# A change to a kernel

A Trainium2 kernel in raw Bass for eight cores. Each change is traced through the code before it is run; then its result is given, and at the end why.

## The inputs

From the reference program:

~~~python
kernel_name = 'mk_sandwich_d1_jaxref_2048_296977'
def setup_inputs(seed: int = 0):
    np.random.seed(seed)
    _w = jnp.asarray
    def _L0_attn_setup():
        import jax, jax.numpy as jnp
        import numpy as np
        D_MODEL = 2048
        NUM_HEADS = 16
        D_HEAD = D_MODEL // NUM_HEADS
        SCALE = 1.0 / np.sqrt(D_HEAD)
        key = jax.random.key(seed)
        ks = jax.random.split(key, 5)
        B, S = (4, 2048)
        qkv = jax.random.normal(ks[0], (B, S, D_MODEL), dtype=jnp.float32)
        in_proj = jax.random.normal(ks[1], (3 * D_MODEL, D_MODEL), dtype=jnp.float32) * (1.0 / np.sqrt(D_MODEL))
        in_proj_bias = jnp.zeros((3 * D_MODEL,), dtype=jnp.float32)
        out_w = jax.random.normal(ks[2], (D_MODEL, D_MODEL), dtype=jnp.float32) * (1.0 / np.sqrt(D_MODEL))
        out_b = jnp.zeros((D_MODEL,), dtype=jnp.float32)
        alibi_slopes = (2.0 ** (-jnp.linspace(1.0, 8.0, NUM_HEADS))).astype(jnp.float32)
        return {'qkv': qkv, 'in_proj': in_proj, 'in_proj_bias': in_proj_bias, 'out_w': out_w, 'out_b': out_b, 'alibi_slopes': alibi_slopes}
    _L0_attn_in = _L0_attn_setup()
    def _L0_ffn_setup():
        import jax, jax.numpy as jnp
        import numpy as np
        EPS = 1e-08
        def _quantize(w):
            gamma = jnp.mean(jnp.abs(w))
            return jnp.clip(jnp.round(w / (gamma + EPS)), -1.0, 1.0)
        def _bitlinear(x, w):
            return jnp.matmul(x, _quantize(w).T)
        key = jax.random.key(seed)
        k1, k2, k3, k4 = jax.random.split(key, 4)
        d, h = (2048, 5632)
        x = jax.random.normal(k1, (4, 2048, d), dtype=jnp.float32)
        w1 = jax.random.normal(k2, (h, d), dtype=jnp.float32)
        w2 = jax.random.normal(k3, (h, d), dtype=jnp.float32)
        w3 = jax.random.normal(k4, (d, h), dtype=jnp.float32)
        return {'x': x, 'w1': w1, 'w2': w2, 'w3': w3}
    _L0_ffn_in = _L0_ffn_setup()
    _d = {
        "L0_attn_qkv": _L0_attn_in["qkv"],
        "L0_attn_in_proj": _L0_attn_in["in_proj"],
        "L0_attn_in_proj_bias": _L0_attn_in["in_proj_bias"],
        "L0_attn_out_w": _L0_attn_in["out_w"],
        "L0_attn_out_b": _L0_attn_in["out_b"],
        "L0_attn_alibi_slopes": _L0_attn_in["alibi_slopes"],
        "L0_ffn_w1": _L0_ffn_in["w1"],
        "L0_ffn_w2": _L0_ffn_in["w2"],
        "L0_ffn_w3": _L0_ffn_in["w3"],
    }
    _x0 = _d["L0_attn_qkv"]
    _d["L0_attn_qkv"] = jax.random.normal(jax.random.fold_in(jax.random.key(seed), 1), (8, 4096, 2048), dtype=_x0.dtype)
    del _x0
    return _d
~~~

## The kernel

This version passes the check below. Parts that the changes do not touch are left out, as marked.

~~~python
import contextlib
import numpy as np
import ml_dtypes
import concourse.bass as bass
import concourse.mybir as mybir
from concourse.bass_utils import run_bass_kernel_spmd
F32 = mybir.dt.float32
BF16 = mybir.dt.bfloat16
F8 = mybir.dt.float8e4
AF = mybir.ActivationFunctionType
ALU = mybir.AluOpType
AX = mybir.AxisListType
D = 2048
T = 4096
H = 16
FF = 5632
NF = FF // 128
NTT = T // 128
# ... lines 19 to 22 left out
CLAMP = 1e-10
NE_FF = FF * D
# ... lines 25 to 37 stand in the diff
class Plan:
    def __init__(self):
# ... lines 40 to 45 left out
        self.first = []
# ... lines 47 to 72 left out
    def stream(self):
# ... lines 74 to 79 stand in the diff
                self.slots.append(("mm", len(self.units) - 1, part))
        def proj(b):
            self.seg["O", b] = len(self.slots)
# ... lines 83 to 88 stand in the diff
                for half in range(2):
                    self.slots.append(("tr", b, t, half))
# ... lines 91 to 95 left out
        def down(b, cs):
            self.seg["D", b, cs[0]] = len(self.slots)
# ... lines 98 to 104 stand in the diff
        for b in range(1, NB):
# ... lines 106 to 110 left out
    def merge(self):
        seg = self.seg
        side = []
        def spread(lo, hi, p0, p1):
# ... lines 115 to 143 stand in the diff
                side.append((p + 16.5, 0, ("pow",)))
                side.append((p + 22.5, 0, ("ln2", b, t, 2)))
            q = seg["U", b]
            for t in range(4):
                p = q + 20 + 80 * t
# ... lines 149 to 156 stand in the diff
            side.append((z + 4 * t + 1, 0, ("pow",)))
            side.append((z + 4 * t + 6, 0, ("ln3", NB - 1, t, 1)))
# ... lines 159 to 164 stand in the diff
        self.gm_unit, self.gm_bank, self.before, self.bank = {}, {}, {}, {}
        for ev in self.events:
# ... lines 167 to 171 left out
            elif ev[0] == "mm":
                kind, b, i, k = self.units[ev[1]]
# ... lines 174 to 190 stand in the diff
        self.xlist = []
        self.stat = {}
        nstat = 0
        for ev in self.events:
# ... lines 195 to 205 left out
        for k, item in enumerate(self.xlist):
# ... lines 207 to 210 left out
def build():
    nc = bass.Bass("TRN2", target_bir_lowering=False, dynamic_dma_scratch_size=4096)
    pl = Plan()
    def inp(name, shape, dt=F32):
        return nc.dram_tensor(name, shape, dt, kind="ExternalInput")
    def tmp(name, shape, dt=BF16):
        return nc.dram_tensor(name, shape, dt, kind="Internal")
    x_in = inp("x", [T, D])
    wqk = inp("wqk", [32, 128, 2048])
    wv = inp("wv", [16, 128, 2048])
    bqk = inp("bqk", [128, 32])
    bvr = inp("bvr", [D])
    bvc = inp("bvc", [128, 16])
    oww = inp("oww", [16 * 128, 2048])
    owb = inp("owb", [D])
    alibi = inp("alibi", [H])
    w1 = inp("w1", [NF, 128, 2048])
    w2 = inp("w2", [NF, 128, 2048])
    w3 = inp("w3", [NF, 128, 2048])
# ... lines 230 to 233 left out
    y_out = nc.dram_tensor("y", [T, D], F32, kind="ExternalOutput")
    QS = tmp("QS", [H, 128, T])
# ... lines 236 to 246 stand in the diff
        return nc.alloc_sbuf_tensor(name, shape, dt)
# ... lines 248 to 252 left out
    gthr = sb("gthr", [128, 6])
    half = sb("half", [128, 1])
    neg1 = sb("neg1", [128, 1])
    S = {}
    def sems(*names):
        for n in names:
            S[n] = nc.alloc_semaphore(n)
# ... lines 260 to 277 stand in the diff
            return q // 8, q % 8
# ... lines 279 to 282 left out
        with contextlib.ExitStack() as stack:
            xnT = stack.enter_context(nc.sbuf_tensor("xnT", [128, 16, T], BF16))
            fbuf = stack.enter_context(nc.sbuf_tensor("fbuf", [128, FRA, D], F32))
            xn = stack.enter_context(nc.sbuf_tensor("xn", [128, 2, D], BF16))
            wbuf = stack.enter_context(nc.sbuf_tensor("wbuf", [128, WRA, 2048], BF16))
# ... lines 288 to 312 left out
            def _(sp):
# ... lines 314 to 326 left out
                for fi in range(FRA, NTT + NSTRIP):
                    sp.wait_ge(S["fd"], fi - FRA + 1)
                    if fi < NTT:
                        src = x_in.ap()[fi * 128:(fi + 1) * 128, :]
                    else:
                        wi, f, _q = strip_kind(fi - NTT)
                        src = (w1, w2, w3)[wi].ap()[f]
# ... lines 334 to 346 stand in the diff
                    src = wqk.ap()[u] if u < 32 else wv.ap()[u - 32]
                    if u >= WRA:
                        o = u - WRA
                        if o < PRE:
                            g.wait_ge(S["mm_pe"], 28 + o + 1)
                        elif o < 32:
                            g.wait_ge(S["mm_pe"], 8 * o + 8)
                        else:
                            c, gg = (o - 32) // 4, (o - 32) % 4
# ... lines 356 to 362 stand in the diff
                g.wait_ge(S["set_dve"], 1)
                for tt in range(NTT):
                    g.wait_ge(S["stk"], tt + 1)
                    g.tensor_tensor(lst[:, tt % 2, 27:28], lst[:, tt % 2, 26:27], half[:, 0:1],
# ... lines 367 to 376 stand in the diff
                        g.wait_ge(S["g_st"], 16)
                        g.dma_start(gbc[:, 0:2, :].rearrange("p a b -> p (a b)"),
                                    GSA.ap().rearrange("p a -> (p a)").partition_broadcast(128)
                                    ).then_inc(S["g_ld"], 16)
                    if u == 40:
                        g.wait_ge(S["gsum"], 2)
                        g.dma_start(GSB.ap(), gcol[:, NGAM + 2:NGAM + 3]).then_inc(S["g_st"], 16)
                        g.wait_ge(S["g_st"], 32)
# ... lines 385 to 391 stand in the diff
                    t.wait_ge(S["fd"], tt + 1)
                    if tt >= 2:
                        t.wait_ge(S["fm_act"], tt - 1)
                    ins = None
                    for kc in range(16):
                        ins = t.transpose(ptb[tt % 2][:, kc * 128:(kc + 1) * 128],
# ... lines 398 to 423 left out
                            turn(4 * s + 7)
# ... lines 425 to 431 stand in the diff
                                t.wait_ge(S["wl%d" % (u % WRA)], 16 * (u // WRA + 1))
                            ins = None
                            for j in range(4):
                                tt = 4 * qd + j
# ... lines 436 to 442 stand in the diff
                                                   xnT[:, kc, tt * 128:(tt + 1) * 128],
                                                   wbuf[:, u % WRA, k4 * 512:(k4 + 1) * 512],
# ... lines 445 to 453 stand in the diff
                            ins = None
                            for hl in range(4):
                                for kc in range(16):
                                    u = 32 + 4 * c + kc // 4
                                    o = (kc % 4) * 512 + hl * 128
                                    ins = t.matmul(
# ... lines 460 to 464 left out
            def _(sc):
# ... lines 466 to 484 left out
                sc.wait_ge(S["set_dve"], 1)
                for tt in range(4):
                    turned(tt)
                for s in range(8):
                    for m in range(PRE):
                        evict(PRE * s + m)
                        if s < 7 and m < 3:
# ... lines 492 to 504 stand in the diff
                    sc.dma_start(
                        VS.ap()[4 * c:4 * c + 4].rearrange("h p x -> p h x")[:, :, qd * 512:(qd + 1) * 512],
# ... lines 507 to 514 stand in the diff
                def mark(ins):
                    own[0] += 1
                    ins.then_inc(S["dve_own"], 1)
                    return own[0]
                def done(k):
                    v.wait_ge(S["dve_own"], k)
# ... lines 521 to 550 left out
                def strip(i):
# ... lines 552 to 577 left out
                    if j >= 2:
                        v.wait_ge(S["wq%d" % (j % 2)], 16 * (j // 2))
                    v.scalar_tensor_tensor(xn[:, j % 2, :].bitcast(F8)[:, 0:D], fbuf[:, fi % FRA, :],
# ... lines 581 to 587 stand in the diff
                        v.wait_ge(S["bv_ld%d" % (c % 2)], 16 * (c // 2 + 1))
                    if qi >= 2 and j == 0:
                        v.wait_ge(S["vst%d" % (qi % 2)], 16 * (qi // 2))
                    v.tensor_tensor(vstage[:, qi % 2, :, j, :],
                                    mmb[j][:].rearrange("p (h d) -> p h d", h=4),
                                    bvb[:, c % 2, :].rearrange("p (h d) -> p h d", h=4),
                                    ALU.add).then_inc(S["vev"], 1)
# ... lines 595 to 603 left out
                def tails(c):
                    v.wait_ge(S["cc_pe"], c + 1)
                    for hl in range(4):
                        h = 4 * c + hl
                        k = mark(v.tensor_scalar(ctmp[:, hl % 2, :], ntab[:], bvcol[:, h:h + 1], None,
                                                 ALU.mult))
                        done(k)
                        k = mark(v.scalar_tensor_tensor(
                            ccol[:, h, :], ptb[c % 2][:].bitcast(F32)[:, hl * 32:(hl + 1) * 32], CLAMP,
                            ctmp[:, hl % 2, :], ALU.mult, ALU.add))
                        done(k)
                    v.nop().then_inc(S["cc_dve"], 1)
# ... lines 616 to 620 left out
                v.tensor_copy(bcol[:, 48:64], bcol[:, 16:32]).then_inc(S["set_dve"], 1)
# ... lines 622 to 628 left out
                for q in range(PRE * 8, QTOT):
                    if 40 <= q < 104 and q % 4 == 0:
                        kc = (q - 40) // 4
                        v.wait_ge(S["fm_act"], NTT)
# ... lines 633 to 635 left out
                        if kc == 15:
                            done(k)
                            suffix()
# ... lines 639 to 648 stand in the diff
                v.wait_ge(S["g_ld"], 32)
# ... lines 650 to 653 left out
    def phase_b():
# ... lines 655 to 671 stand in the diff
            qb = stack.enter_context(nc.sbuf_tensor("qb", [128, 4, 512], BF16))
            kb = stack.enter_context(nc.sbuf_tensor("kb", [128, 4, 512], BF16))
# ... lines 674 to 677 left out
            cz = stack.enter_context(nc.sbuf_tensor("cz", [128, 512], BF16))
            zs = stack.enter_context(nc.sbuf_tensor("zs", [128, 512], F32))
# ... lines 680 to 687 stand in the diff
            psf2 = stack.enter_context(nc.psum_tensor("psf2", [128, 512], F32))
# ... lines 689 to 693 left out
            blk = stack.enter_context(nc.Block())
# ... lines 695 to 702 stand in the diff
                return pl.before[key] + 1
            def stat_of(ev):
                kind = 2 if ev[0] == "ln3" else ev[3]
                return st[:, kind, ev[2], :]
            @blk.sync
# ... lines 708 to 725 stand in the diff
                    item = pl.xlist[k]
                    if k >= 2:
                        sp.wait_ge(S["xd"], k - 1)
# ... lines 729 to 735 stand in the diff
                        if item[0] == "ln3":
                            k2 = pl.xuse["ln2", item[1], item[2]]
                            sp.wait_ge(S["xst%d" % (k2 % 2)], 16 * pl.xst_cnt[k2])
                    sp.dma_start(xsl[:, k % 2, :], src).then_inc(S["xl%d" % (k % 2)], 16)
                def obload(ci):
# ... lines 741 to 773 stand in the diff
                        k = pl.xuse["ln2", ev[1], ev[2]]
                        r0 = 512 * ev[1] + 128 * ev[2]
                        sp.wait_ge(S["x2k"], 4 * ev[1] + ev[2] + 1)
# ... lines 777 to 790 left out
            def _(g):
# ... lines 792 to 811 left out
                def vload(p):
                    if 4 * p >= NS:
                        return
# ... lines 815 to 820 stand in the diff
                    g.wait_ge(S["czk"], n + 1)
                    if n >= 2:
                        g.wait_ge(S["pve"], n - 1)
                    g.tensor_tensor(iz[:, n % 2, :], zs[:], neg1[:].broadcast_to([128, 512]),
                                    ALU.pow).then_inc(S["izk"], 1)
                def finish(n):
# ... lines 827 to 830 left out
                    g.tensor_tensor(asg[:, n % 2, :].rearrange("p (a b) -> p a b", b=128),
                                    atm[:, n % 2, :].rearrange("p (a b) -> p a b", b=128),
                                    ccol[:, h, 4 * b:4 * b + 4].unsqueeze(2).broadcast_to([128, 4, 128]),
                                    ALU.add).then_inc(S["fin"], 1)
# ... lines 835 to 848 stand in the diff
                        if e < NS and steps[e][1] == 4 * (steps[e][0] // 16) + 3:
# ... lines 850 to 874 left out
            def _(t):
# ... lines 876 to 909 left out
                                 qb[:, n % 4, q0:512], start=True, stop=True).then_inc(S["s_kt"], 1)
                def slot(u, part):
                    kind, b, i, j = pl.units[u]
                    if part == 0:
                        t.wait_ge(S["wb%d" % (u % WR)], 16 * (u // WR + 1))
                    ins = None
                    if kind == "U":
                        key = ("U", b, i, j)
                        bk = pl.bank[key]
                        if part == 0 and pl.before[key]:
                            t.wait_ge(S["ev%d" % bk], pl.before[key])
                        if part == 0 and i == 0 and j == 0:
                            for hf in range(2):
                                for tq in (2, 3):
                                    k2 = ("tr", b, tq, hf)
                                    t.wait_ge(S["ev%d" % pl.bank[k2]], ev_need(k2))
                        for kc in range(4 * part, 4 * part + 4):
                            ins = t.matmul(psF[bk][:], ternary(u)[:, kc * 128:(kc + 1) * 128],
# ... lines 928 to 933 stand in the diff
                            t.wait_ge(S["att_ld%d" % j], 16 * (b + 1))
                        if j == 0 and pl.before[key]:
                            t.wait_ge(S["ev%d" % part], pl.before[key])
                        for hl in range(4):
                            ins = t.matmul(psF[part][:],
# ... lines 939 to 978 left out
            def _(sc):
                def exps(e):
                    n, s = steps[e]
# ... lines 982 to 988 stand in the diff
                        col = h * 32 + 32 + kt - (4 * b + ql) - 1
                        ins = sc.activation(eb[:, et(e) + ql * 128:et(e) + (ql + 1) * 128],
                                            psS[e % 2][:, ql * 128:(ql + 1) * 128], AF.Exp,
                                            bias=jtab[:, col:col + 1])
                    ins.then_inc(S["e_kt"], 1)
                def zcopy(n):
                    sc.wait_ge(S["zk"], n + 1)
# ... lines 996 to 1033 left out
            def _(v):
                own = [0]
                def mark(ins):
                    own[0] += 1
                    ins.then_inc(S["dve_b"], 1)
                    return own[0]
                def done(k):
                    v.wait_ge(S["dve_b"], k)
# ... lines 1042 to 1136 left out
                def ln3(ev):
# ... lines 1138 to 1142 left out
                    else:
                        k = pl.xuse["ln3", b, tq]
                        xt = xsl[:, k % 2, :]
# ... lines 1146 to 1148 left out
                        v.scalar_tensor_tensor(xt, o3[:, tq, :], a[:, 27:28], xt, ALU.mult,
                                               ALU.add).then_inc(S["xd"], 1)
# ... lines 1151 to 1171 stand in the diff
                        att(ev[1])
# ... lines 1173 to 1178 left out
                    elif ev[0] == "mm":
                        kind, b, i, j = pl.units[ev[1]]
                        part = ev[2]
                        if kind == "U" and j == 1 and part == 3:
                            key = ("U", b, i, 1)
                            bk = pl.bank[key]
                            k2 = ("U", b, i, 0)
                            v.wait_ge(S["gm"], pl.gm_bank[key])
# ... lines 1187 to 1203 stand in the diff
                            v.tensor_copy(o3[:, part, i * 512:(i + 1) * 512],
                                          psF[part][:]).then_inc(S["ev%d" % part], 1)
# ... lines 1206 to 1247 left out
~~~

## The check

Each version is built for the chip and then run in the instruction-level simulator with its race detector on. The run must end, and the outputs must be finite and agree with the reference within bounds. A version can fail by a data race, a semaphore race, a deadlock, NaN or inf, wrong values, a read of memory that it has not written, or a refusal by the build. The simulator fills memory that was never written with NaN and refuses most reads of bytes that still belong to an earlier tile.

## Change 1, to the kernel above

~~~diff
--- before.py
+++ after.py
@@ -25,13 +25,15 @@
 BF = ml_dtypes.bfloat16
 PRE = 4
 WRA = 5
-SRA = 4
+SRA = 8
 FRA = 3
 NGAM = 3 * NF
-NSTRIP = NGAM + 2 * NF
-STRIPU = 224 + 128
-WR = 6
+NQA = 36
+NSTRIP = NGAM + NQA
+STRIPU = 224 + 64
+WR = 5
 ER = 40
+EARLY = 16
 PVLAG = 7
 def strips_after(i):
     return ((i + 1) * NSTRIP) // STRIPU
@@ -74,6 +76,7 @@
         self.units = []
         self.slots = []
         self.seg = {}
+        self.vslot = {}
         def unit(kind, b, i, j):
             self.units.append((kind, b, i, j))
             for part in range(4):
@@ -83,6 +86,17 @@
             for c in range(4):
                 for hg in range(4):
                     unit("O", b, c, hg)
+        def late(cs):
+            self.seg["V", cs[0]] = len(self.slots)
+            for c in cs:
+                u0 = len(self.units)
+                for gg in range(4):
+                    self.units.append(("V", 0, c, gg))
+                for s in range(4):
+                    self.vslot[c, s] = len(self.slots)
+                    for gg in range(4):
+                        for j in range(4):
+                            self.slots.append(("mm", u0 + gg, 4 * s + j))
         def turn(b):
             self.seg["T", b] = len(self.slots)
             for t in range(4):
@@ -98,7 +112,9 @@
             for c in cs:
                 for g in range(11):
                     unit("D", b, c, g)
+        late([0, 1])
         proj(0)
+        late([2, 3])
         turn(0)
         up(0)
         down(0, [0])
@@ -115,29 +131,29 @@
             for i, e in enumerate(range(lo, hi)):
                 side.append((p0 + (p1 - p0) * (i + 0.5) / (hi - lo), 1, ("att", e)))
         d = self.done_at
-        fill = 40
-        spread(0, d[0] + 1, -2.0, -1.0)
+        o0 = seg["O", 0]
+        spread(0, d[0] + 1, 0.0, o0 - 12)
         for hg in range(4):
-            side.append((-0.9 + 0.01 * hg, 0, ("attld", 0, hg)))
-        t0 = seg["T", 0]
-        for i in range(fill):
-            side.append((t0 - 0.9 + 0.8 * i / fill, 1, ("att", d[0] + 1 + i)))
+            side.append((o0 - (20 if hg < 3 else 8) + 0.1 * hg, 0, ("attld", 0, hg)))
+        for c in range(4):
+            for i in range(4):
+                side.append((self.vslot[c, i] + 22.5, 0, ("vst", c, i)))
         for t in range(4):
-            side.append((t0 - 0.9 + 0.08 * t, 0, ("ln2", 0, t, 0)))
-            side.append((t0 - 0.86 + 0.08 * t, 0, ("pow",)))
-            side.append((t0 - 0.8 + 0.2 * t, 0, ("ln2", 0, t, 1)))
-            side.append((t0 - 0.7 + 0.2 * t, 0, ("pow",)))
-            side.append((t0 - 0.65 + 0.2 * t, 0, ("ln2", 0, t, 2)))
+            p = seg["V", 2] + 3 + 26 * t
+            side.append((p + 0.5, 0, ("ln2", 0, t, 0)))
+            side.append((p + 4.5, 0, ("pow",)))
+            side.append((p + 9.5, 0, ("ln2", 0, t, 1)))
+            side.append((p + 15.5, 0, ("pow",)))
+            side.append((p + 20.5, 0, ("ln2", 0, t, 2)))
         for b in range(1, NB):
-            lo = d[0] + 1 + fill if b == 1 else d[b - 1] + 1
-            p0 = t0 if b == 1 else seg["O", b - 1] - 20
+            lo = d[b - 1] + 1
+            p0 = seg["O", b - 1] - (12 if b == 1 else 20)
             p1 = seg["O", b] - 20
             spread(lo, d[b] + 1, p0, p1)
             for hg in range(4):
                 side.append((seg["O", b] - (40 if hg < 3 else 18) + 0.1 * hg, 0, ("attld", b, hg)))
-            q = seg["D", b - 1, 1] + 3
             for t in range(4):
-                p = q + 30 * t
+                p = seg["D", b - 1, 1] + 3 + 30 * t
                 side.append((p + 0.5, 0, ("ln2", b, t, 0)))
                 side.append((p + 4.5, 0, ("pow",)))
                 side.append((p + 10.5, 0, ("ln2", b, t, 1)))
@@ -149,8 +165,15 @@
                 side.append((p + 0.5, 0, ("ln3", b - 1, t, 0)))
                 side.append((p + 5.5, 0, ("pow",)))
                 side.append((p + 15.5, 0, ("ln3", b - 1, t, 1)))
-        for i in range(NF):
-            side.append((seg["U", 0] + 8 * i + 4.5, 0, ("q3", i)))
+        u0 = seg["U", 0]
+        for i in range(NQA, NGAM):
+            if i < 64:
+                p = 2.5 + (seg["T", 0] - 12) * (i - NQA) / (64 - NQA)
+            elif i < 2 * NF:
+                p = u0 + 8 * (i - 64) + 4.5
+            else:
+                p = u0 + 196.5 + 7.4 * (i - 2 * NF)
+            side.append((p, 0, ("q3", i)))
         z = float(len(self.slots))
         for t in range(4):
             side.append((z + 4 * t, 0, ("ln3", NB - 1, t, 0)))
@@ -159,6 +182,8 @@
         rows = [(float(p), 0.5, s) for p, s in enumerate(self.slots)] + side
         rows.sort(key=lambda x: (x[0], x[1]))
         self.events = [x[2] for x in rows]
+    def unit_end(self, ev):
+        return ev[2] == (15 if self.units[ev[1]][0] == "V" else 3)
     def count(self):
         gm = 0
         uses = [0, 0, 0, 0]
@@ -174,17 +199,19 @@
                 part = ev[2]
                 if kind == "U":
                     key, j, head, tail = ("U", b, i, k), (2 * i + k) % 4, part == 0, part == 3
+                elif kind == "V":
+                    key, j, head, tail = ("V", i, part // 4, part % 4), part % 4, k == 0, k == 3
                 else:
                     last = 3 if kind == "O" else 10
                     key, j, head, tail = (kind, b, i, part), part, k == 0, k == last
                 if head:
                     self.bank[key], self.before[key] = j, uses[j]
                     uses[j] += 1
-                if tail or part == 3:
+                if tail or self.unit_end(ev):
                     gm += 1
                 if tail:
                     self.gm_bank[key] = gm
-                if part == 3:
+                if self.unit_end(ev):
                     self.gm_unit[ev[1]] = gm
         self.uses = uses
         self.xuse = {}
@@ -236,11 +263,11 @@
     KS = tmp("KS", [H, 128, T])
     VS = tmp("VS", [H, 128, T])
     ATT = tmp("ATT", [NB, 128, H * 512])
-    OWQ = tmp("OWQ", [16 * 128, 2048])
     W1Q = tmp("W1Q", [NF, 128, 2048], F8)
     W2Q = tmp("W2Q", [NF, 128, 2048], F8)
     W3Q = tmp("W3Q", [NF, 128, 2048], F8)
     X2S = tmp("X2S", [T, D], F32)
+    XNS = tmp("XNS", [4, 128, 16 * 512])
     GSA = tmp("GSA", [128, 2], F32)
     GSB = tmp("GSB", [128, 1], F32)
     def sb(name, shape, dt=F32):
@@ -260,18 +287,18 @@
     def phase_a():
         sems("c_ld", "bv_ld0", "bv_ld1", "f_ld0", "f_ld1", "f_ld2", "fd", "stk", "rsk", "tr_pe", "fm_act",
              "mm_pe", "wv_pe", "ev_act", "vev", "dve_own",
-             "xs_rdy", "cc_pe", "cc_dve", "gsum", "g_st", "g_ld", "gthr_k", "ow_st", "set_dve",
+             "xs_rdy", "cc_pe", "cc_dve", "gsum", "g_st", "g_ld", "gthr_k", "set_dve",
              "wq0", "wq1")
         for i in range(WRA):
             sems("wl%d" % i)
         for i in range(SRA):
             sems("qst%d" % i)
-        sems("vst0", "vst1")
+        sems("vst0", "vst1", "xns_st")
         QTOT = 256
         def strip_kind(i):
             if i < NGAM:
                 return i // NF, i % NF, False
-            return (i - NGAM) // NF, (i - NGAM) % NF, True
+            return (i - NGAM) % 2, (i - NGAM) // 2, True
         def group_of(q):
             if q < PRE * 8:
                 return q % PRE, q // PRE
@@ -334,13 +361,13 @@
                     sp.dma_start(fbuf[:, fi % FRA, :], src).then_inc(S["f_ld%d" % (fi % FRA)], 16)
                     j = fi - FRA - NTT - NGAM
                     if j >= 0:
-                        dst = (W1Q if j < NF else W2Q).ap()[j % NF]
+                        dst = (W1Q, W2Q)[j % 2].ap()[j // 2]
                         sp.dma_start(dst, xn[:, j % 2, :].bitcast(F8)[:, 0:D]).then_inc(S["wq%d" % (j % 2)], 16)
-                for j in range(2 * NF - FRA, 2 * NF):
+                for j in range(NQA - FRA, NQA):
                     sp.wait_ge(S["fd"], NTT + NGAM + j + 1)
-                    sp.dma_start(W2Q.ap()[j % NF], xn[:, j % 2, :].bitcast(F8)[:, 0:D]).then_inc(S["wq%d" % (j % 2)], 16)
-                sp.wait_ge(S["wq0"], 16 * NF)
-                sp.wait_ge(S["wq1"], 16 * NF)
+                    sp.dma_start((W1Q, W2Q)[j % 2].ap()[j // 2], xn[:, j % 2, :].bitcast(F8)[:, 0:D]).then_inc(S["wq%d" % (j % 2)], 16)
+                sp.wait_ge(S["wq0"], 16 * (NQA // 2))
+                sp.wait_ge(S["wq1"], 16 * (NQA // 2))
             @blk.gpsimd
             def _(g):
                 def wload(u):
@@ -356,7 +383,7 @@
                             if gg < 3:
                                 g.wait_ge(S["wv_pe"], 3 * c + gg + 1)
                             else:
-                                g.wait_ge(S["mm_pe"], QTOT + 32 * c + 32)
+                                g.wait_ge(S["mm_pe"], QTOT + 16 * c + 16)
                     g.dma_start(wbuf[:, u % WRA, :], src).then_inc(S["wl%d" % (u % WRA)], 16)
                 for u in range(WRA):
                     wload(u)
@@ -367,10 +394,6 @@
                                     ALU.pow).then_inc(S["rsk"], 1)
                 for u in range(WRA, 48):
                     wload(u)
-                    if 10 <= u < 26:
-                        i = u - 10
-                        g.dma_start(OWQ.ap()[i * 128:(i + 1) * 128, :],
-                                    oww.ap()[i * 128:(i + 1) * 128, :]).then_inc(S["ow_st"], 16)
                     if u == 29:
                         g.wait_ge(S["gsum"], 1)
                         g.dma_start(GSA.ap(), gcol[:, NGAM:NGAM + 2]).then_inc(S["g_st"], 16)
@@ -385,7 +408,6 @@
                         g.dma_start(gbc[:, 2, :],
                                     GSB.ap().rearrange("p a -> (p a)").partition_broadcast(128)
                                     ).then_inc(S["g_ld"], 16)
-                g.wait_ge(S["ow_st"], 16 * 16)
             @blk.tensor
             def _(t):
                 def turn(tt):
@@ -425,7 +447,7 @@
                 for q in range(PRE * 8, QTOT):
                     group(q)
                 for c in range(4):
-                    for qd in range(8):
+                    for qd in range(4):
                         for gg in range(4):
                             u = 32 + 4 * c + gg
                             if qd == 0:
@@ -436,7 +458,7 @@
                                 if gg == 0 and c == 0 and qd == 0:
                                     t.wait_ge(S["ev_act"], QTOT - 3 + j)
                                 elif gg == 0:
-                                    t.wait_ge(S["vev"], 32 * c + 4 * (qd - 1) + j + 1)
+                                    t.wait_ge(S["vev"], 16 * c + 4 * (qd - 1) + j + 1)
                                 for k4 in range(4):
                                     kc = 4 * gg + k4
                                     ins = t.matmul(mmb[j][:],
@@ -445,9 +467,9 @@
                                                    start=(kc == 0), stop=(kc == 15))
                                 if gg == 3:
                                     ins.then_inc(S["mm_pe"], 1)
-                            if gg < 3 and qd == 7:
+                            if gg < 3 and qd == 3:
                                 ins.then_inc(S["wv_pe"], 1)
-                        if qd == 5:
+                        if qd == 2:
                             t.wait_ge(S["xs_rdy"], 1)
                             if c >= 2:
                                 t.wait_ge(S["cc_dve"], c - 1)
@@ -492,13 +514,17 @@
                             turned(4 * s + 4 + m)
                         if s < 7 and m == 2:
                             turned(4 * s + 7)
+                sc.wait_ge(S["fm_act"], NTT)
+                for i in range(4):
+                    sc.dma_start(XNS.ap()[i].rearrange("p (k t) -> p k t", t=512),
+                                 xnT[:, :, (4 + i) * 512:(5 + i) * 512]).then_inc(S["xns_st"], 16)
                 for q in range(PRE * 8, QTOT):
                     evict(q)
                 store(QTOT - 1)
-                for i in range(32):
-                    c, qd = i // 8, i % 8
+                for i in range(16):
+                    c, qd = i // 4, i % 4
                     sc.wait_ge(S["vev"], 4 * i + 4)
-                    if qd == 7 and c < 2:
+                    if qd == 3 and c < 2:
                         sc.dma_start(bvb[:, c, :],
                                      bvr.ap()[(c + 2) * 512:(c + 3) * 512].partition_broadcast(128)
                                      ).then_inc(S["bv_ld%d" % c], 16)
@@ -507,8 +533,9 @@
                         vstage[:, i % 2].rearrange("p h k d -> p h (k d)")).then_inc(S["vst%d" % (i % 2)], 16)
                 for i in range(SRA):
                     sc.wait_ge(S["qst%d" % i], 16 * (QTOT // SRA))
-                sc.wait_ge(S["vst0"], 16 * 16)
-                sc.wait_ge(S["vst1"], 16 * 16)
+                sc.wait_ge(S["vst0"], 16 * 8)
+                sc.wait_ge(S["vst1"], 16 * 8)
+                sc.wait_ge(S["xns_st"], 16 * 4)
             @blk.vector
             def _(v):
                 own = [0]
@@ -581,7 +608,7 @@
                                            gthr[:, 2 * wi:2 * wi + 1], qneg[:],
                                            ALU.is_gt, ALU.subtract, saturate=False).then_inc(S["fd"], 1)
                 def vout(i):
-                    c, qd, j = i // 32, (i % 32) // 4, i % 4
+                    c, qd, j = i // 16, (i % 16) // 4, i % 4
                     qi = i // 4
                     v.wait_ge(S["mm_pe"], QTOT + i + 1)
                     if qd == 0 and j == 0:
@@ -639,10 +666,10 @@
                     while ns < strips_after(q - PRE * 8):
                         strip(ns)
                         ns += 1
-                for i in range(128):
+                for i in range(64):
                     vout(i)
-                    if i % 32 == 27:
-                        tails(i // 32)
+                    if i % 16 == 11:
+                        tails(i // 16)
                     while ns < strips_after(224 + i):
                         strip(ns)
                         ns += 1
@@ -655,17 +682,16 @@
         NS, steps, first, end = pl.NS, pl.steps, pl.first, pl.end
         sems("att_ld0", "att_ld1", "att_ld2", "att_ld3", "s_kt", "e_kt", "zhl", "zk", "czk", "clk",
              "pvk", "pve", "fin", "as0", "as1", "gm", "ev0", "ev1", "ev2", "ev3", "dve_b",
-             "stk_b", "rsk_b", "izk", "xd", "x2k", "xl0", "xl1", "xst0", "xst1", "ob_ld0", "ob_ld1",
-             "w3s0", "w3s1", "l3k")
+             "stk_b", "rsk_b", "izk", "xd", "x2k", "xl0", "xl1", "xst0", "xst1", "ob_ld",
+             "qs0", "qs1", "l3k", "xv_ld0", "xv_ld1", "xv_ld2", "xv_ld3", "bv_ld", "vs0", "vs1")
         for i in range(WR):
             sems("wb%d" % i)
         for i in range(4):
             sems("kl%d" % i, "vl%d" % i, "ql%d" % i)
         with contextlib.ExitStack() as stack:
             xa = stack.enter_context(nc.sbuf_tensor("xa", [128, 16, 512], BF16))
-            hid = stack.enter_context(nc.sbuf_tensor("hid", [128, NF, 512], BF16))
+            big = stack.enter_context(nc.sbuf_tensor("big", [128, 32768], BF16))
             o1 = stack.enter_context(nc.sbuf_tensor("ob1", [128, 4, D], BF16))
-            o3 = stack.enter_context(nc.sbuf_tensor("ob3", [128, 4, D], BF16))
             wst = stack.enter_context(nc.sbuf_tensor("wst", [128, WR, 2048], BF16))
             xsl = stack.enter_context(nc.sbuf_tensor("xsl", [128, 2, D], F32))
             eb = stack.enter_context(nc.sbuf_tensor("eb", [128, ER * 512], BF16))
@@ -680,8 +706,9 @@
             iz = stack.enter_context(nc.sbuf_tensor("iz", [128, 2, 512], F32))
             atm = stack.enter_context(nc.sbuf_tensor("atm", [128, 2, 512], F32))
             asg = stack.enter_context(nc.sbuf_tensor("asg", [128, 2, 512], BF16))
-            obb = stack.enter_context(nc.sbuf_tensor("obb", [128, 2, 512], F32))
-            tg = stack.enter_context(nc.sbuf_tensor("tg", [128, 2, 512], F32))
+            obb = stack.enter_context(nc.sbuf_tensor("obb", [128, 512], F32))
+            qn = stack.enter_context(nc.sbuf_tensor("qn", [128, D], F8))
+            qo = stack.enter_context(nc.sbuf_tensor("qo", [128, 2, D], F8))
             st = stack.enter_context(nc.sbuf_tensor("st", [128, 3, 4, 32], F32))
             psf0 = stack.enter_context(nc.psum_tensor("psf0", [128, 512], F32))
             psf1 = stack.enter_context(nc.psum_tensor("psf1", [128, 512], F32))
@@ -695,8 +722,15 @@
             psF = [psf0, psf1, psf2, psf3]
             psS = [pss0, pss1]
             psA = [psa0, psa1]
+            xv = big[:].rearrange("p (s k t) -> p s k t", s=4, k=16)
+            hid = big[:, 0:NF * 512].rearrange("p (f t) -> p f t", t=512)
+            o3 = big[:, NF * 512:NF * 512 + 8192].rearrange("p (t d) -> p t d", t=4)
+            tg = big[:, 30720:32768].bitcast(F32).rearrange("p (a b) -> p a b", a=2)
+            vsg = eb[:, EARLY * 512:EARLY * 512 + 4096].rearrange("p (i h k d) -> p i h k d", i=2, h=4, k=4)
+            bv2 = eb[:, EARLY * 512 + 4096:EARLY * 512 + 8192].bitcast(F32)
+            G2 = first[32]
             def et(g):
-                return (g % ER) * 512
+                return (g % EARLY if g < G2 else (g - G2) % ER) * 512
             def ternary(u):
                 return wst[:, u % WR, :].bitcast(F8)[:, 0:2048]
             def ev_need(key):
@@ -708,18 +742,15 @@
             def _(sp):
                 def wload(u):
                     kind, b, i, j = pl.units[u]
-                    if kind == "O":
-                        src = OWQ.ap()[(4 * i + j) * 128:(4 * i + j + 1) * 128, :]
-                    elif kind == "U":
+                    if kind == "U":
                         src = (W1Q if j == 0 else W2Q).ap()[i]
                     else:
                         src = W3Q.ap()[11 * i + j]
-                        if b == 0:
-                            q = 11 * i + j
-                            sp.wait_ge(S["w3s%d" % (q % 2)], 16 * (q // 2 + 1))
-                    if u >= WR:
-                        sp.wait_ge(S["gm"], pl.gm_unit[u - WR])
-                    sp.dma_start(wst[:, u % WR, :] if kind == "O" else ternary(u), src).then_inc(S["wb%d" % (u % WR)], 16)
+                    q = (2 * i + j if kind == "U" else 2 * NF + 11 * i + j) - NQA
+                    if b == 0 and q >= 0:
+                        sp.wait_ge(S["qs%d" % (q % 2)], 16 * (q // 2 + 1))
+                    sp.wait_ge(S["gm"], pl.gm_unit[u - WR])
+                    sp.dma_start(ternary(u), src).then_inc(S["wb%d" % (u % WR)], 16)
                 def xload(k):
                     if k >= len(pl.xlist):
                         return
@@ -729,7 +760,8 @@
                         if pl.xst_cnt[k - 2]:
                             sp.wait_ge(S["xst%d" % (k % 2)], 16 * pl.xst_cnt[k - 2])
                     if item[0] == "q3":
-                        src = w3.ap()[item[1]]
+                        q = item[1]
+                        src = (w1, w2)[q % 2].ap()[q // 2] if q < 2 * NF else w3.ap()[q - 2 * NF]
                     else:
                         r0 = 512 * item[1] + 128 * item[2]
                         src = (x_in if item[0] == "ln2" else X2S).ap()[r0:r0 + 128, :]
@@ -741,33 +773,42 @@
                     if ci >= 4 * NB:
                         return
                     c = ci % 4
-                    if ci >= 2:
-                        b2, c2 = (ci - 2) // 4, (ci - 2) % 4
-                        sp.wait_ge(S["ev3"], ev_need(("O", b2, c2, 3)))
-                    sp.dma_start(obb[:, ci % 2, :],
-                                 owb.ap()[c * 512:(c + 1) * 512].partition_broadcast(128)
-                                 ).then_inc(S["ob_ld%d" % (ci % 2)], 16)
-                for u in range(WR):
-                    wload(u)
+                    if ci >= 1:
+                        sp.wait_ge(S["ev3"], ev_need(("O", (ci - 1) // 4, (ci - 1) % 4, 3)))
+                    sp.dma_start(obb[:], owb.ap()[c * 512:(c + 1) * 512].partition_broadcast(128)
+                                 ).then_inc(S["ob_ld"], 16)
+                def vstore(c, i):
+                    k = 4 * c + i
+                    sp.wait_ge(S["ev3"], ev_need(("V", c, i, 3)))
+                    sp.dma_start(
+                        VS.ap()[4 * c:4 * c + 4].rearrange("h p x -> p h x")[:, :, (4 + i) * 512:(5 + i) * 512],
+                        vsg[:, k % 2].rearrange("p h k d -> p h (k d)")).then_inc(S["vs%d" % (k % 2)], 16)
+                for i in range(4):
+                    sp.dma_start(xv[:, i].rearrange("p k t -> p (k t)"), XNS.ap()[i]
+                                 ).then_inc(S["xv_ld%d" % i], 16)
+                sp.dma_start(bv2, bvr.ap().partition_broadcast(128)).then_inc(S["bv_ld"], 16)
                 xload(0)
                 xload(1)
                 obload(0)
-                obload(1)
                 for ev in pl.events:
-                    if ev[0] == "mm" and ev[2] == 3:
+                    if ev[0] == "mm" and pl.unit_end(ev):
                         u = ev[1]
-                        if u + WR < len(pl.units):
+                        if u + WR < len(pl.units) and pl.units[u + WR][0] in "UD":
                             wload(u + WR)
                         kind, b, i, j = pl.units[u]
-                        if kind == "O" and (j == 0 and i >= 1):
-                            obload(4 * b + i + 1)
+                        if kind == "O" and j == 0 and i >= 1:
+                            obload(4 * b + i)
                         if kind == "U" and i == 1 and j == 0:
-                            obload(4 * b + 5)
+                            obload(4 * b + 4)
+                    elif ev[0] == "vst":
+                        vstore(ev[1], ev[2])
                     elif ev[0] == "q3":
-                        k = pl.xuse["q3", ev[1]]
+                        q = ev[1]
+                        k = pl.xuse["q3", q]
+                        dst = (W1Q, W2Q)[q % 2].ap()[q // 2] if q < 2 * NF else W3Q.ap()[q - 2 * NF]
                         sp.wait_ge(S["xd"], k + 1)
-                        sp.dma_start(W3Q.ap()[ev[1]], o1[:, 2 + ev[1] % 2, :].bitcast(F8)[:, 0:D]
-                                     ).then_inc(S["w3s%d" % (ev[1] % 2)], 16)
+                        sp.dma_start(dst, qo[:, (q - NQA) % 2, :]
+                                     ).then_inc(S["qs%d" % ((q - NQA) % 2)], 16)
                         if k >= 1:
                             xload(k + 1)
                     elif ev[0] == "ln2" and ev[3] == 2:
@@ -815,6 +856,9 @@
                     h, k = piece(p)
                     if p >= 4:
                         g.wait_ge(S["pvk"], 4 * (p - 4) + 4)
+                    if p == first[64] // 4:
+                        g.wait_ge(S["vs0"], 16 * 8)
+                        g.wait_ge(S["vs1"], 16 * 8)
                     g.dma_start(vb[:, p % 4, :], VS.ap()[h][:, k * 512:(k + 1) * 512]
                                 ).then_inc(S["vl%d" % (p % 4)], 16)
                 def inverse(n):
@@ -835,14 +879,27 @@
                     g.wait_ge(S["fin"], n + 1)
                     g.dma_start(ATT.ap()[b][:, h * 512:(h + 1) * 512], asg[:, n % 2, :]
                                 ).then_inc(S["as%d" % (n % 2)], 16)
+                def oload(u):
+                    kind, _b, i, j = pl.units[u]
+                    if u >= WR:
+                        g.wait_ge(S["gm"], pl.gm_unit[u - WR])
+                    src = (wv.ap()[4 * i + j] if kind == "V" else
+                           oww.ap()[(4 * i + j) * 128:(4 * i + j + 1) * 128, :])
+                    g.dma_start(wst[:, u % WR, :], src).then_inc(S["wb%d" % (u % WR)], 16)
                 nst = 0
                 order = sorted(pl.stat, key=lambda e: pl.stat[e])
+                for u in range(WR):
+                    oload(u)
                 for i in range(4):
                     qload(i)
                     kload(i)
                     vload(i)
                 for ev in pl.events:
-                    if ev[0] == "att":
+                    if ev[0] == "mm" and pl.unit_end(ev):
+                        u = ev[1] + WR
+                        if u < len(pl.units) and pl.units[u][0] in "VO":
+                            oload(u)
+                    elif ev[0] == "att":
                         e = ev[1]
                         if e < NS and e % 4 == 3:
                             kload((e + 13) // 4)
@@ -928,6 +985,20 @@
                                            xa[:, kc, :], start=(kc == 0), stop=(kc == 15))
                         if part == 3:
                             ins.then_inc(S["gm"], 1)
+                    elif kind == "V":
+                        sl, tq = part // 4, part % 4
+                        key = ("V", i, sl, tq)
+                        if i == 0 and j == 0 and tq == 0:
+                            t.wait_ge(S["xv_ld%d" % sl], 16)
+                        if j == 0 and pl.before[key]:
+                            t.wait_ge(S["ev%d" % tq], pl.before[key])
+                        for k4 in range(4):
+                            ins = t.matmul(psF[tq][:],
+                                           xv[:, sl, 4 * j + k4, tq * 128:(tq + 1) * 128],
+                                           wst[:, u % WR, k4 * 512:(k4 + 1) * 512],
+                                           start=(j == 0 and k4 == 0), stop=(j == 3 and k4 == 3))
+                        if j == 3 or part == 15:
+                            ins.then_inc(S["gm"], 1)
                     elif kind == "O":
                         key = ("O", b, i, part)
                         if part == 0 and i == 0:
@@ -982,7 +1053,12 @@
                     b, h = n // 16, n % 16
                     kt = 4 * b + s if s < 4 else s - 4
                     sc.wait_ge(S["s_kt"], e + 1)
-                    if e >= ER:
+                    if EARLY <= e < G2 + EARLY:
+                        sc.wait_ge(S["pvk"], e - EARLY + 1)
+                    elif e == G2 + EARLY:
+                        sc.wait_ge(S["vs0"], 16 * 8)
+                        sc.wait_ge(S["vs1"], 16 * 8)
+                    elif e >= G2 + ER:
                         sc.wait_ge(S["pvk"], e - ER + 1)
                     ins = None
                     for ql in range(s if s < 4 else 0, 4):
@@ -1151,21 +1227,20 @@
                         if tq == 3:
                             v.wait_ge(S["xd"], k + 1)
                             v.nop().then_inc(S["l3k"], 4)
-                def quant(i):
-                    k = pl.xuse["q3", i]
+                def quant(q):
+                    k = pl.xuse["q3", q]
                     xt = xsl[:, k % 2, :]
+                    i = q - NQA
+                    wi = q % 2 if q < 2 * NF else 2
                     v.wait_ge(S["xl%d" % (k % 2)], 16 * (k // 2 + 1))
-                    if i == 0:
-                        for hf in range(2):
-                            for tq in (2, 3):
-                                v.wait_ge(S["gm"], pl.gm_bank["tr", 0, tq, hf])
+                    if i >= 1:
+                        v.wait_ge(S["xd"], pl.xuse["q3", q - 1] + 1)
+                    done(mark(v.tensor_scalar(qn[:], xt, gthr[:, 2 * wi + 1:2 * wi + 2], None, ALU.is_lt,
+                                              saturate=False)))
                     if i >= 2:
-                        v.wait_ge(S["xd"], k)
-                    done(mark(v.tensor_scalar(o1[:, i % 2, :], xt, gthr[:, 5:6], None, ALU.is_lt)))
-                    if i >= 2:
-                        v.wait_ge(S["w3s%d" % (i % 2)], 16 * (i // 2))
-                    v.scalar_tensor_tensor(o1[:, 2 + i % 2, :].bitcast(F8)[:, 0:D], xt, gthr[:, 4:5],
-                                           o1[:, i % 2, :], ALU.is_gt, ALU.subtract,
+                        v.wait_ge(S["qs%d" % (i % 2)], 16 * (i // 2))
+                    v.scalar_tensor_tensor(qo[:, i % 2, :], xt, gthr[:, 2 * wi:2 * wi + 1], qn[:],
+                                           ALU.is_gt, ALU.subtract,
                                            saturate=False).then_inc(S["xd"], 1)
                 for ev in pl.events:
                     if ev[0] == "att":
@@ -1187,17 +1262,26 @@
                             v.wait_ge(S["ev%d" % pl.bank[k2]], ev_need(k2))
                             v.scalar_tensor_tensor(hid[:, i, :], tg[:, i % 2, :], 1.0, psF[bk][:],
                                                    ALU.add, ALU.mult).then_inc(S["ev%d" % bk], 1)
+                        elif kind == "V" and j == 3:
+                            sl, tq = part // 4, part % 4
+                            key = ("V", i, sl, tq)
+                            k = 4 * i + sl
+                            v.wait_ge(S["gm"], pl.gm_bank[key])
+                            if k == 0 and tq == 0:
+                                v.wait_ge(S["bv_ld"], 16)
+                            if k >= 2 and tq == 0:
+                                v.wait_ge(S["vs%d" % (k % 2)], 16 * (k // 2))
+                            v.tensor_tensor(vsg[:, k % 2, :, tq, :],
+                                            psF[tq][:].rearrange("p (h d) -> p h d", h=4),
+                                            bv2[:, i * 512:(i + 1) * 512].rearrange("p (h d) -> p h d", h=4),
+                                            ALU.add).then_inc(S["ev%d" % tq], 1)
                         elif kind == "O" and j == 3:
                             key = ("O", b, i, part)
-                            ci = 4 * b + i
                             v.wait_ge(S["gm"], pl.gm_bank[key])
                             if part == 0:
-                                v.wait_ge(S["ob_ld%d" % (ci % 2)], 16 * (ci // 2 + 1))
-                            if b == 1 and i == 0 and part == 0:
-                                v.wait_ge(S["w3s0"], 16 * (NF // 2))
-                                v.wait_ge(S["w3s1"], 16 * (NF // 2))
+                                v.wait_ge(S["ob_ld"], 16 * (4 * b + i + 1))
                             v.tensor_tensor(o1[:, part, i * 512:(i + 1) * 512], psF[part][:],
-                                            obb[:, ci % 2, :], ALU.add).then_inc(S["ev%d" % part], 1)
+                                            obb[:], ALU.add).then_inc(S["ev%d" % part], 1)
                         elif kind == "D" and j == 10 and part % 2 == 1:
                             key = ("D", b, i, part)
                             v.wait_ge(S["gm"], pl.gm_bank[key])
~~~

### Trace

1. The hunks, in order.
- Constants: SRA 8, NQA 36, NSTRIP 168, STRIPU 288, WR 5, EARLY 16.
- Plan: "V" units and `late`; side events moved (att, attld, ln2, q3) and vst added; `unit_end`; V keys in `count`.
- DRAM: OWQ removed, XNS added.
- Phase A: V only for qd 0..3; 36 quantised strips instead of 88; XNS stores on the ACT queue.
- Phase B memory: `big` aliases xv/hid/o3/tg; eb also holds vsg and bv2; obb single; qn and qo new.
- Phase B queues: SP loads U/D weights and stores V; gpsimd loads V/O weights; quant handles q = 36..131; DVE evicts V.

2. Space in phase B. Old hid 45056 + o3 16384 + wst 24576 + obb 4096 + tg 4096 = 94208 bytes. New big 65536 + wst 20480 + obb 2048 + qn 2048 + qo 4096 = 94208. No growth. Phase A's staging size for SRA is in left-out lines.

3. Do the views of `big` fit? hid takes elements 0..22527, o3 22528..30719, tg 30720..32767 (1024 F32). xv covers all 32768. xv is read only by V matmuls; tg and hid are first written after a U matmul's `gm`. The Trainium skill states that MATMULs complete in program order, so V reads are over by then.

4. eb. G2 = first[32] = 16·4 + 16·8 = 192, a multiple of 16, so slot e−G2 for e = 192..207 was last held by e−16, and `sc.wait_ge(S["pvk"], e - EARLY + 1)` covers it. vsg takes 8192..12287 and bv2 12288..16383. At e = 208 the waits on vs0 and vs1 at 128 close both, since all 16 stores follow the V evictions. V keys from column 2048 on are first needed at n = 64; piece 160 carries the same waits.

5. Phase A counts. V groups: i = 16c+4qd+j, 64 in all; `QTOT + 16*c + 16` matches. cc follows qd 2, `tails` follows i%16 == 11, and the PE's qd 3 needs vev 16c+9..16c+12, already given by then. Stores: 16, eight per vst. xnT is read for the XNS stores after `fm_act` reaches 32, which 4+28 `turned` calls supply. Strip 132, the first quantised one, falls at vout(3); it needs gthr for w1/w2, whose GSA load is issued at u == 29, before the V weights. These agree.

6. gm for V: `count` steps at k==3 or part 15, and the PE increments on `j == 3 or part == 15`. wb slots receive loads from two queues, but load u waits gm_unit[u-5], which follows the PE's wait on load u−5. obb: `obload(ci)` waits ev3 of ci−1, and ob_ld is waited at 16·(ci+1). Both are ordered.

7. W1Q/W2Q/W3Q: U's 2i+j−36 and D's 88+11i+j−36 are the same q as quant's i, on qs[q%2] with count q//2+1. qo slot reuse waits 16·(i//2). Consistent.

8. The xsl ring. Two slots serve q3, ln2 and ln3 items in xlist order. `xload(0)` and `xload(1)` come first; afterwards the q3 branch does `sp.wait_ge(S["xd"], k + 1)`, the store, then `xload(k + 1)`. Load k+1 is thus issued only once the count shows item k done. Can a q3 event now fall inside an ln2 item that still holds its slot?

9. Positions. V0/V1 128 slots, O0 64, V2/V3 128: T0 = 320, U0 = 328. Early q3 events sit at 2.5 + 308·m/28 = 2.5 + 11m. ln2(0,t) stages 1 and 2 are at 195+26t+9.5 and +20.5; for t = 0 that is 204.5 and 215.5. q3 m = 19 is at 211.5, between them. In the old plan all b = 0 ln2 events preceded every q3, and the last q3 preceded the D part, so no such interleaving existed.

10. What does SP do there? Let ln2 be item k and that q3 item k+1. SP's printed ln2 branch runs at stage 2, waiting x2k; the load it issues is in left-out lines. If load k+1 is issued there, DVE's quant at 211.5 waits `xl` for it, SP waits at the same q3 event for xd, and neither reaches stage 2. If xlist instead numbers ln2 at stage 2, stage 1 wants a load that is issued only after the q3 behind it. An unseen earlier load could rescue this single q3.

11. A place where one extra load does not help: the later q3 events, `u0 + 196.5 + 7.4 * (i - 2 * NF)`. Relative to U0, U takes 352 slots, D(0,[0]) 44, O(1) 64, so `seg["D", 0, 1]` is 460. The order of O(1) before that D segment is in left-out lines, but ln2(1) reads O(1)'s output and starts at D+3, so O(1) must precede. ln2(1,0) has p = 463, stage 1 at 473.5, stage 2 at 485.5 (`p + 22.5`). q3 offsets 38 and 39 fall at 477.7 and 485.1: two quants inside one ln2 item.

12. Run it: ln2 is item k, the quants k+1 and k+2. Suppose load k+1 did arrive. The first quant raises xd to k+1, because ln2's own increment must wait for stage 2, which still reads the slot. SP at that q3 event waits xd ≥ k+2. DVE moves to the second quant, whose load k+2 SP issues only behind that wait; DVE waits `xl` for it, and the wait after that, `v.wait_ge(S["xd"], pl.xuse["q3", q - 1] + 1)`, is also k+2. The missing increment belongs to ln2 stage 2, behind it on DVE's own queue. DVE stands there for ever. ln2's xd line itself is left out, but a release before stage 2 would free a tile still in use.

13. Is the new wait gentler than the old `xd >= k`? It avoids waiting for ln2 by name, but xd is a plain count, so an unfinished ln2 leaves it one short all the same.

14. Weighing: memory aliasing, V counts and weight queues close. The xsl ring does not: it assumes items finish in order, and the new q3 placement breaks that, first likely at position 211.5 and in any case near U0+485. The wait is on the engine's own later work, so the schedule cannot save it. The forecast is a hang, the remaining doubt being the left-out ln2 lines.

Verdict before the run: it deadlocks (chance of passing: 19 in 100).

### Result

The version deadlocked.

~~~text
DeadlockException: Deadlock detected!
simulate(): machine quiescent with 5 timeline(s) still parked — deadlock:
  Core 0: DVE waits for SP, SP waits for DVE.
  Core 0: DVE is stuck at I-65192 (EventSemaphore, just before kernel.py:1238): xl0 (Sem168) is 160 and must be >= 176. SP I-9830 (DMACopy, kernel.py:771) would add 16, but comes 10 instructions after I-9820, where SP is stuck; 69 more instructions would add to it.
  Core 0: SP is stuck at I-9820 (EventSemaphore, just before kernel.py:810): xd (Sem166) is 19 and must be >= 21. DVE I-65197 (TensorScalarPtr, kernel.py:1242) would add 1, but comes 5 instructions after I-65192, where DVE is stuck; 140 more instructions would add to it.
  Core 0: ACT is stuck at I-49965 (EventSemaphore, just before kernel.py:1066): s_kt (Sem146) is 102 and must be >= 103. PE I-18516 (Matmult, kernel.py:966) would add 1, but comes 15 instructions after I-18501, where PE is stuck; 2201 more instructions would add to it.
  Core 0: PE is stuck at I-18501 (EventSemaphore, just before kernel.py:996): ev0 (Sem158) is 13 and must be >= 14. DVE I-65209 (TensorTensor, kernel.py:1274) would add 1, but comes 17 instructions after I-65192, where DVE is stuck; 258 more instructions would add to it.
  Core 0: PL is stuck at I-13201 (EventSemaphore, just before kernel.py:928): stk_b (Sem163) is 2 and must be >= 3. DVE I-65229 (TensorScalarPtr, kernel.py:1185) would add 1, but comes 37 instructions after I-65192, where DVE is stuck; 93 more instructions would add to it.
~~~

## Trying a fix

Steps 9 and 10 found this fault. Item 20 is the q3 event at 211.5: DVE needs `xl0` 176 but has 160, SP needs `xd` 21 but has 19. Item 19, `ln2(0,0)`, is open until 215.5. Steps 11 and 12 name the same slip near U0+485; both need separated spans.

~~~diff
--- before.py
+++ after.py
@@ -167,4 +167,5 @@
                 side.append((p + 15.5, 0, ("ln3", b - 1, t, 1)))
         u0 = seg["U", 0]
+        at = {s: x for x, _r, s in side if s[0] == "ln2"}
         for i in range(NQA, NGAM):
             if i < 64:
@@ -174,4 +175,8 @@
             else:
                 p = u0 + 196.5 + 7.4 * (i - 2 * NF)
+            for b in range(NB):
+                for t in range(4):
+                    if at["ln2", b, t, 1] <= p < at["ln2", b, t, 2]:
+                        p = at["ln2", b, t, 2] + 0.25
             side.append((p, 0, ("q3", i)))
         z = float(len(self.slots))
~~~

Early q3 events at 211.5, 233.5, 266.5 and 288.5 move behind their ln2, and so do U0 offsets 477.7, 485.1, 507.3 and 514.7. Equal positions keep their order under the stable sort. The last strip moves to U0+515.75, still before its weight load near U0+570. Space and counts do not change. The remaining risk is a race or wrong value later in phase B, which the hang hid; the printed counts for `big`, `eb` and the weight ring close. Chance of passing: 72 in 100.

The patched version stopped with an error in the simulator.

~~~text
RuntimeError: Attempt to update semaphore #185 wb2 but it's being used by a software dma
~~~

### A second try, on top of the first

The run got past the ring's first blocked place, then met a fault that the hang had hidden. Its message names `wb2`, which a software DMA holds. Change 1 put phase B's V and O loads on `g.dma_start` in `oload`, while `wload` still issues U and D loads with `sp.dma_start`; both add to `wb%d` of `u % WR`. Batch 0 has 8 V, 16 O and 8 V units, so unit 32 is the first U, and 32 % 5 = 2: SP's first load adds to the semaphore that Pool's loads used. Every slot repeats this. A repair has to give each queue its own semaphore per slot and the PE a count of that queue's loads alone. The casting V and O loads must stay on Pool, so splitting the semaphores keeps the change's plan.

~~~diff
--- before.py
+++ after.py
@@ -691,5 +691,5 @@
              "qs0", "qs1", "l3k", "xv_ld0", "xv_ld1", "xv_ld2", "xv_ld3", "bv_ld", "vs0", "vs1")
         for i in range(WR):
-            sems("wb%d" % i)
+            sems("wb%d" % i, "wo%d" % i)
         for i in range(4):
             sems("kl%d" % i, "vl%d" % i, "ql%d" % i)
@@ -737,4 +737,8 @@
             def et(g):
                 return (g % EARLY if g < G2 else (g - G2) % ER) * 512
+            def wneed(u):
+                soft = pl.units[u][0] in "VO"
+                cnt = sum(1 for w in range(u % WR, u + 1, WR) if (pl.units[w][0] in "VO") == soft)
+                return S[("wo%d" if soft else "wb%d") % (u % WR)], 16 * cnt
             def ternary(u):
                 return wst[:, u % WR, :].bitcast(F8)[:, 0:2048]
@@ -891,5 +895,5 @@
                     src = (wv.ap()[4 * i + j] if kind == "V" else
                            oww.ap()[(4 * i + j) * 128:(4 * i + j + 1) * 128, :])
-                    g.dma_start(wst[:, u % WR, :], src).then_inc(S["wb%d" % (u % WR)], 16)
+                    g.dma_start(wst[:, u % WR, :], src).then_inc(S["wo%d" % (u % WR)], 16)
                 nst = 0
                 order = sorted(pl.stat, key=lambda e: pl.stat[e])
@@ -974,5 +978,5 @@
                     kind, b, i, j = pl.units[u]
                     if part == 0:
-                        t.wait_ge(S["wb%d" % (u % WR)], 16 * (u // WR + 1))
+                        t.wait_ge(*wneed(u))
                     ins = None
                     if kind == "U":
~~~

`wo0` to `wo4` are raised only by Pool and `wb0` to `wb4` only by SP. Each PE wait counts the loads of its own kind in that slot up to its unit, and `gm_unit[u - WR]` still orders a load after the slot's last reader on either queue. Five semaphores are added; the message's number 185 leaves room below 256. No other printed semaphore mixes the two DMA kinds. The later U0 windows and the switch of `eb` at step 208 have yet to run. Chance of passing: 77 in 100.

The patched version passed the check.

The run confirms both patches together: the order holds, the split semaphores are accepted, and phase B's later parts gave no race or wrong value. The patched version was not run on a chip. It cures both faults. Eight quants run later in the schedule, and V and O loads stay on Pool. The second try calls separate semaphores something that a repair has to have; that is too strict, since issuing the U and D loads from Pool as well would also leave one kind of DMA on each `wb%d`. The U0 windows were not tested alone: the message on `wb2` came first, so their need rests on the trace's arithmetic.

## Why change 1 failed

Two rules decide the case. Where the load of item k + 1 is issued only at item k's last stage, items that share a slot ring and one plain count must finish in item order, so here no quant may stand between an ln2 tile's stages 1 and 2. Before the change, b = 0 ln2 events preceded U and q3 lay inside it. A chip would hang too (not run). The second comes from the simulator's refusal: a hardware DMA may not raise a semaphore that is being used by a software DMA. Before, SP alone issued the printed weight loads of phase B. No run shown says what a chip does with a semaphore that both kinds raise.

The trace in hindsight. Steps 9 and 10 decided it. Step 10 left open where the load is issued, resting on left-out lines; the first message settles that it comes after SP's stuck wait, so no earlier load rescues it. It also confirms step 14's "first likely at position 211.5". The second site, in steps 11 and 12, was not reached in the failing version. Its arithmetic holds, given O(1) before that D segment; the patched version moves both quants behind stage 2. Step 6 checked counts and order for two queues on one `wb` slot. Those hold, but it did not ask whether both kinds of DMA may raise one semaphore, and that stopped the first try. Step 14's "weight queues close" was therefore too wide.

To carry over. When events that share a slot ring and a plain completion count are moved in a schedule, check that no item's event falls between the first and last stage of another item holding a slot, and where the next load is issued relative to the loader's own wait. When loads move to another queue, check also which kind of DMA raises each semaphore.
